# A change to a kernel

A Trainium2 kernel in raw Bass. Each change is traced through the code before it is run; then its result is given, and at the end why.

## The inputs

The reference program's inputs, by name, type and shape:

~~~text
x: float32 [2, 512, 1024]
ctx_4096: float32 [2, 1024, 1024]
g_xattn: float32 [2]
g_ffn: float32 [2]
L0_xattn_x1_scale: float32 [1]
L0_xattn_x1_zp: float32 [1]
L0_xattn_x2_scale: float32 [1]
L0_xattn_x2_zp: float32 [1]
L0_ffn_W_org: float32 [1024, 1024]
L0_ffn_lora_down: float32 [8, 1024, 64]
L0_ffn_lora_up: float32 [8, 64, 1024]
L0_ffn_lora_keys: float32 [8, 128]
L0_ffn_Wq: float32 [128, 1024]
L1_xattn_Wq: float32 [1024, 1024]
L1_xattn_Wk: float32 [1024, 256]
L1_xattn_Wv: float32 [1024, 256]
L1_xattn_Wo: float32 [1024, 1024]
L1_ffn_gate_w: float32 [1025, 3]
L1_ffn_gate_b: float32 [3]
L1_ffn_w1: float32 [3, 1024, 1024]
L1_ffn_b1: float32 [3, 1024]
L1_ffn_w2: float32 [3, 1024, 1024]
L1_ffn_b2: float32 [3, 1024]
~~~

## The kernel

This version passes the check below. Parts that the changes do not touch are left out, as marked.

~~~python
from contextlib import ExitStack
import numpy as np
import concourse.bass as bass
from concourse import mybir
F32 = mybir.dt.float32
BF16 = mybir.dt.bfloat16
I32 = mybir.dt.int32
ALU = mybir.AluOpType
ACT = mybir.ActivationFunctionType
AX = mybir.AxisListType
P = 128
B, S, D = 2, 512, 1024
SC = 1024
KT = D // P
TT = B * S // P
TB = S // P
# ... lines 17 to 20 left out
HEADS, KV_HEADS, HD = 32, 8, 32
REP = HEADS // KV_HEADS
KVD = KV_HEADS * HD
GROUPS = B * KV_HEADS
STEPS = REP * SC // P
EXPERTS, TOPK = 3, 2
SLOTS = B * TOPK
VISION = int(S * 0.3)
# ... lines 29 to 32 left out
WT_LAYOUT = [("kv", 4), ("down", 4), ("org", 8), ("up", 4), ("q", 8), ("o", 8)]
N_WT = sum(n for _, n in WT_LAYOUT)
WT_AT = {name: sum(n for _, n in WT_LAYOUT[:i]) for i, (name, _) in enumerate(WT_LAYOUT)}
# ... lines 36 to 38 left out
RING_E = 4
CHUNKS = [("T", 0, k) for k in range(KT)] + [("T", 1, 0), ("T", 1, 1)]
for _k in range(KT):
    CHUNKS += [("N", *divmod(2 * _k + j, KT)) for j in range(2)] + ([("T", 1, _k + 2)] if _k + 2 < KT else [])
RING = 6
CH0 = 2
# ... lines 45 to 64 stand in the diff
    return v[:, :].rearrange("p (k n) -> p k n", k=KT)
def xt_tile(xt, t, i):
    return per_tile(xt)[:, 4 * i:4 * i + 4, ds(t, P)]
def build(nc, x, ctx_nat, ctx_t, wts, lora_q, lora_keys, scalars, gate_w, w1, b1, w2, b2, out):
    with ExitStack() as ctx:
        def sb(name, shape, dt):
            return ctx.enter_context(nc.sbuf_tensor(name, shape, dt))
        def sem(name):
            return ctx.enter_context(nc.semaphore(name))
        X = sb("X", [P, TT * D], F32)
        XTh = sb("XTh", [P, KT * TT * P], BF16)
        XTl = sb("XTl", [P, KT * TT * P], BF16)
        R = [sb(f"R{i}", [P, KT * D], BF16) for i in range(6)]
        V = sb("V", [P, B * KT * KVD], F32)
        stage_w = [sb(f"stage_w{i}", [P, D], F32) for i in range(2)]
        stage_c = [sb(f"stage_c{i}", [P, D], F32) for i in range(2)]
        xn = [sb(f"xn{i}", [P, D], F32) for i in range(2)]
        identf = sb("identf", [P, P], F32)
        identb = sb("identb", [P, P], BF16)
        onesf = sb("onesf", [P, P], F32)
        onesb = sb("onesb", [P, P], BF16)
        zero = sb("zero", [P, 1], F32)
# ... lines 87 to 94 left out
        carrier = sb("carrier", [P, 1], F32)
        rterm = sb("rterm", [P, TT], F32)
        rowq = sb("rowq", [P, TT], F32)
        mean = sb("mean", [P, B, KT], F32)
        lq = sb("lq", [P, B], F32)
        keys = sb("keys", [P, E_LORA], F32)
# ... lines 101 to 109 stand in the diff
        b1t = sb("b1t", [P, EXPERTS * KT], F32)
        rowabs = sb("rowabs", [P, TT], F32)
        AM = sb("AM", [P, B, 2, TB], F32)
        AS = sb("AS", [P, B, 2], F32)
        rt = sb("rt", [P, B, 4], F32)
        rb = sb("rb", [P, B, EXPERTS], F32)
# ... lines 116 to 123 left out
        kv_h, kv_l = R[0][:, 0:half_r], R[0][:, half_r:]
        down_h, down_l = R[0][:, 0:half_r], R[0][:, half_r:]
        ct_h, ct_l = R[2], R[3]
        Q2 = [R[4], R[5]]
        XQ = XTl
        ring = [st[:, :] for st in stage_c] + [XTh[:, :].bitcast(F32)[:, i * D:(i + 1) * D] for i in range(RING - 2)]
        kb = [[R[1][:, b * half_r + i * 2 * SC:b * half_r + (i + 1) * 2 * SC] for i in range(2)] for b in range(B)]
        junk_q = R[1][:, half_r:half_r + D]
        CB = R[1][:, 0:half_r].bitcast(F32).rearrange("p (b n) -> p b n", b=B)
        org_h, org_l = R[2], R[3]
        up_h, up_l = R[1][:, 0:half_r], R[1][:, half_r:]
        HT_h, HT_l = R[4][:, 0:half_r], R[4][:, half_r:]
        LQW = R[5][:, 0:2 * KT * P].bitcast(F32)
# ... lines 137 to 147 stand in the diff
        rec, onat = xn[1][:, 0:S], xn[1][:, S:]
        w1_h, w1_l, w2_h, w2_l = R[0], R[1], R[2], R[3]
        hid = R[5][:, :].bitcast(F32)
        b2b = xn[0]
        eo = [xn[1][:, 0:HALF], xn[1][:, HALF:]]
        junk = V[:, 0:D // 2].bitcast(BF16)
        stage_e = stage_w + stage_c
        bank = [ctx.enter_context(nc.psum_tensor(f"bank{i}", [P, HALF], F32)) for i in range(8)]
        bank_b = [b[:, :].bitcast(BF16) for b in bank]
        k_scr = nc.dram_tensor("k_scr", [B, 2, KVD, SC], BF16, kind="Internal").ap()
        q_scr = nc.dram_tensor("q_scr", [KT, B, 2, P, S], BF16, kind="Internal").ap()
# ... lines 159 to 187 left out
        k_out = sem("k_out")
# ... lines 189 to 192 left out
        nat_mm = sem("nat_mm")
# ... lines 194 to 207 left out
        q_mm = sem("q_mm")
        q_hi = sem("q_hi")
        q_lo = sem("q_lo")
        q_out = [sem(f"q_out{i}") for i in range(4)]
        minus_row = sem("minus_row")
        qk_in = [sem(f"qk_in{i}") for i in range(3)]
        vs_done = sem("vs_done")
# ... lines 215 to 223 stand in the diff
        p_add = sem("p_add")
        one_mm = sem("one_mm")
        o_out = sem("o_out")
        sum_out = sem("sum_out")
        rec_done = sem("rec_done")
# ... lines 229 to 256 left out
        def _(sp):
            sp.dma_start(sc[:, :], scalars.to_broadcast([P, N_SC])).then_inc(const_in, 16)
            sp.dma_start(keys[:, :], lora_keys).then_inc(const_in, 16)
            sp.dma_start(gwf[:, :], gate_w).then_inc(const_in, 16)
            sp.dma_start(b1t[:, :], b1).then_inc(const_in, 16)
            def load_weights(first, count):
                for n in range(first, first + count):
                    if n >= 2:
                        sp.wait_ge(wt_done, n - 1)
                    sp.dma_start(stage_w[n % 2][:, :], wts[n]).then_inc(w_in[n % 2], 16)
            def load_context(count):
                for _ in range(count):
                    n = loaded[0]
                    loaded[0] += 1
                    if n >= RING:
                        sp.wait_ge(c_done, n - RING + 1)
                    kind, b, k = CHUNKS[n]
                    sp.dma_start(ring[n % RING], (ctx_t if kind == "T" else ctx_nat)[b, k]).then_inc(c_in[n % RING], 16)
            def load_x(t):
                sp.dma_start(X[:, t * D:(t + 1) * D], x[t]).then_inc(x_in[t], 16)
            loaded = [0]
            load_weights(WT_AT["kv"], 1)
            load_context(2)
            load_weights(WT_AT["kv"] + 1, 1)
# ... lines 281 to 283 left out
            load_weights(WT_AT["kv"] + 2, 1)
            load_context(1)
            load_x(2)
            load_weights(WT_AT["kv"] + 3, 1)
# ... lines 288 to 290 left out
            def keys_out(b):
                sp.wait_ge(k_lo, 4 * (b + 1))
                for part, src in enumerate(kb[b]):
                    sp.dma_start(k_scr[b, part].rearrange("(c p) s -> p c s", c=2),
                                 src.rearrange("p (c s) -> p c s", c=2)).then_inc(k_out, 16)
            load_context(RING)
            keys_out(0)
            load_context(len(CHUNKS) - loaded[0])
            load_weights(WT_AT["down"], 4)
            load_weights(WT_AT["org"], 2)
            keys_out(1)
            load_weights(WT_AT["org"] + 2, 4)
            sp.wait_ge(nat_mm, TT)
            sp.dma_start(LQW, lora_q).then_inc(lqw_in, 16)
            load_weights(WT_AT["org"] + 6, 2)
            load_weights(WT_AT["up"], 4)
            load_weights(WT_AT["q"], 8)
            def queries_out(b, c):
                sp.wait_ge(q_lo, KT * b + c + 1)
# ... lines 310 to 339 stand in the diff
                sp.reg_load(reg, idx[0:1, s:s + 1])
                return sp.snap(reg, min_val=0, max_val=EXPERTS - 1)
            def load_expert(n, w, e, first, last):
                for c in range(first, last):
                    if n + c - N_WT >= RING_E:
                        sp.wait_ge(wt_done, n + c - RING_E + 1)
                    sp.dma_start(stage_e[(n + c - N_WT) % RING_E][:, :],
                                 w[bass.ds(e, 1), c].rearrange("o p n -> (o p) n")).then_inc(expert_in(n + c)[0], 16)
            sp.wait_ge(wt_done, N_WT)
            sp.wait_ge(o_step, O_STEPS * GROUPS)
            sp.wait_ge(st_mm, STEPS * GROUPS)
            e = expert(0)
            load_expert(W1_N(0), w1, e, 0, KT)
            for s in range(SLOTS):
                load_expert(W1_N(s) + KT, w2, e, 0, RING_E)
                if s == 0:
                    sp.wait_ge(turned, 3 * TT - 1)
                else:
                    sp.wait_ge(eo_done, 2 * TB * s)
                sp.dma_start(b2b[:, :], b2[bass.ds(e, 1), :].to_broadcast([P, D])).then_inc(b2_in, 16)
# ... lines 360 to 363 left out
            sp.wait_ge(x_out, 16 * TT)
        @block.gpsimd
        def _(pool):
            pool.memset(zero[:, :], 0.0).then_inc(made, 1)
            pool.memset(identf[:, :], 0.0).then_inc(made, 1)
            pool.memset(onesf[:, :], 1.0).then_inc(made, 1)
            pool.wait_ge(made, 3)
            pool.affine_select(out=identf[:, :], in_=identf[:, :], compare_op=ALU.not_equal, fill=1.0, base=0,
                               pattern=[[-1, P]], channel_multiplier=1).then_inc(made, 1)
            def split(n, stage, hi, lo):
                pool.wait_ge(w_in[stage], 16 * ((n - stage) // 2 + 1) if isinstance(n, int) else 8 * n - 8 * stage + 16)
                pool.tensor_tensor(hi, stage_w[stage][:, :], zero[:, :].to_broadcast([P, D]), ALU.add).then_inc(wt_hi, 1)
                pool.wait_ge(wt_hi, n + 1)
                pool.tensor_tensor(lo, stage_w[stage][:, :], hi, ALU.subtract).then_inc(wt_done, 1)
            def split_group(name, hi, lo):
                first, count = WT_AT[name], dict(WT_LAYOUT)[name]
                with pool.Fori(0, count // 2) as i:
                    for j in range(2):
                        at_col = bass.ds(i * (2 * D) + j * D, D)
                        split(first + 2 * i + j, j, hi[:, at_col], lo[:, at_col])
            split_group("kv", kv_h, kv_l)
            pool.wait_ge(kv_step, B * KT)
            split_group("down", down_h, down_l)
            split_group("org", org_h, org_l)
            pool.wait_ge(k_out, 64)
            pool.wait_ge(x_pre, TT)
            split_group("up", up_h, up_l)
            pool.wait_ge(h_mm, B * JT)
# ... lines 392 to 405 stand in the diff
                    pool.wait_ge(pv_mm, KT * (g - 1))
                b, kv = divmod(g, KV_HEADS)
                src = V[:, b * KT * KVD:(b + 1) * KT * KVD].rearrange("p (t n) -> p t n", t=KT)
                pool.tensor_copy(VS[g % 2].rearrange("p (t n) -> p t n", t=KT), src[:, :, ds(kv, HD)]).then_inc(vs_done, 1)
            def divide(g):
                b, kv = divmod(g, KV_HEADS)
                cols = slice(kv * D + b * S, kv * D + (b + 1) * S)
                if g > 0:
                    pool.wait_ge(o_step, O_STEPS * g)
                pool.wait_ge(rec_done, 4 * (g + 1))
                pool.tensor_tensor(onat, o_raw[g % 2], rec, ALU.mult).then_inc(o_step, 1)
                pool.wait_ge(o_step, O_STEPS * g + 1)
# ... lines 418 to 426 stand in the diff
                    if 4 * g + j >= 2:
                        pool.wait_ge(one_mm, 4 * g + j - 1)
# ... lines 429 to 437 stand in the diff
            for n in range(N_WT, N_WT + 2 * KT * SLOTS):
                hi, lo = ((w1_h, w1_l), (w2_h, w2_l))[(n - N_WT) // KT % 2]
                cols = ds((n - N_WT) % KT, D)
                pool.wait_ge(ew_hi, n - N_WT + 1)
                pool.tensor_tensor(lo[:, cols], stage_e[(n - N_WT) % RING_E][:, :], hi[:, cols],
                                   ALU.subtract).then_inc(wt_done, 1)
        @block.tensor
        def _(pe):
# ... lines 446 to 489 left out
            def turn_quantised(t):
                if t >= 4:
                    pe.wait_ge(xq_t, t - 3)
                for k in range(KT):
                    mm = pe.transpose(bank_b[t % 4][:, k * P:(k + 1) * P], XQ[:, t * D + k * P:t * D + (k + 1) * P],
                                      identb[:, :])
# ... lines 496 to 506 left out
            def turn_behind(n, par, mean_too=False):
                pe.wait_ge(xn_done, TT + n + 1)
                pe.wait_ge(t_lo, 2 * n)
                for k in range(KT):
                    mm = pe.transpose(bank[4 + k // 4][:, (k % 4) * P:(k % 4 + 1) * P], xn[par][:, k * P:(k + 1) * P],
                                      identf[:, :])
                if mean_too:
                    for k in range(KT):
                        c = (n // TB) * KT + k
                        mm = pe.matmul(bank[6][:, c:c + 1], xn[par][:, k * P:(k + 1) * P], onesf[:, 0:1],
# ... lines 517 to 520 left out
            for t in range(TT):
# ... lines 522 to 528 left out
                mm.then_inc(nat_mm, 1)
# ... lines 530 to 539 left out
            def lora_hidden(u):
                b, j = divmod(u, JT)
                if u >= 4:
                    pe.wait_ge(h_lo, u - 3)
                for k in range(KT):
                    mm = triple([bank[u % 4][:, :]], down_h[:, k * ER + j * P:k * ER + (j + 1) * P],
                                down_l[:, k * ER + j * P:k * ER + (j + 1) * P],
                                [XTh[:, k * D + b * S:k * D + (b + 1) * S]], [XTl[:, k * D + b * S:k * D + (b + 1) * S]],
                                k == 0, k == KT - 1)
                mm.then_inc(h_mm, 1)
            pe.wait_ge(wt_done, WT_AT["org"])
# ... lines 551 to 560 left out
            def token_tile(m, t, par, w_h, w_l, lora):
                pe.wait_ge(x_up, 2 * (m - 1))
                outs = [bank[2 * par][:, :], bank[2 * par + 1][:, :]]
                for k in range(KT):
                    cols = bass.ds(k * D + t * P, P)
# ... lines 566 to 569 left out
                if lora:
                    for j in range(JT):
                        cols = bass.ds(j * D + t * P, P)
# ... lines 573 to 576 left out
                mm.then_inc(nat_mm, 1)
# ... lines 578 to 589 left out
            def query_item(item):
                b, c = divmod(item, KT)
                if item >= 4:
                    pe.wait_ge(q_lo, item - 3)
                for k in range(KT):
                    w, r = slice(k * D + c * P, k * D + (c + 1) * P), slice(b * S + k * D, b * S + k * D + S)
                    mm = triple([bank[Q_BANKS[item % 4]][:, :]], q_h[:, w], q_l[:, w], [XTh[:, r]], [XTl[:, r]],
                                k == 0, k == KT - 1)
                mm.then_inc(q_mm, 1)
            def first_queries():
                pe.wait_ge(wt_done, WT_AT["o"])
                pe.wait_ge(t_lo, 2 * (TT + TB))
                for item in range(Q_EARLY):
                    query_item(item)
            pe.wait_ge(h_lo, B * JT)
            pe.wait_ge(wt_done, WT_AT["q"])
            token_phase(TT, org_h, org_l, True, before_last=first_queries)
            pe.wait_ge(x_up, 4 * TT)
            def score_step(u):
                g, n = divmod(u, STEPS)
                h, qt, kh = n // 8, n // 2 % 4, n % 2
                if u >= 3:
# ... lines 612 to 624 stand in the diff
                                   start=first, stop=last)
                return mm
            def weigh(g, kt):
                pe.wait_ge(exp_done, STEPS * g + REP * (kt + 1))
                if kt == 0:
                    pe.wait_ge(vs_done, g + 1)
                    if g > 0:
                        pe.wait_ge(o_out, g)
                over_keys(bank[5], VS[g % 2][:, kt * HD:(kt + 1) * HD], PB[kt % 4], kt == 0,
                          kt == KT - 1).then_inc(pv_mm, 1)
            def total(g, j):
# ... lines 636 to 638 left out
                over_keys(bank[6], onesf[:, 0:HD], PS[j % 2], j == 0, j == KT // 2 - 1).then_inc(one_mm, 1)
            def loaded(g):
                pe.wait_ge(qk_in[g % 3], 96 * (g // 3 + 1))
            def group(g):
                for t in range(STEPS):
                    kt, h = divmod(t, REP)
                    for u in scores_at(STEPS * g + t):
# ... lines 646 to 661 stand in the diff
                        elif g > 0:
                            weigh(g - 1, KT - 1)
                    if t % 8 == 2:
                        if t > 10:
                            total(g, t // 8 - 2)
                        elif g > 0:
                            total(g - 1, KT // 2 - 2 + t // 8)
# ... lines 669 to 679 stand in the diff
            for g in range(GROUPS):
                group(g)
            def output_tile(t):
                m = 2 * TT + t
                pe.wait_ge(x_up, 2 * (m - 1))
                outs = [bank[2 * (t % 2)][:, :], bank[2 * (t % 2) + 1][:, :]]
# ... lines 686 to 691 left out
                mm.then_inc(nat_mm, 1)
# ... lines 693 to 708 left out
            pe.wait_ge(o_step, O_STEPS * KV_HEADS)
            pe.wait_ge(s_max, STEPS * GROUPS)
            output_tile(0)
            total(GROUPS - 1, KT // 2 - 2)
            weigh(GROUPS - 1, KT - 1)
            total(GROUPS - 1, KT // 2 - 1)
# ... lines 715 to 721 stand in the diff
                turn(t - 1)
            pe.wait_ge(o_step, O_STEPS * GROUPS)
            output_tile(TB)
            turn(TB - 1)
            output_tile(TB + 1)
            gate_logits(0)
# ... lines 728 to 731 left out
            def hidden_tile(s, b, f):
                pe.wait_ge(act_done, KT * s + (f - 3))
                for k in range(KT):
                    if f == 0:
                        pe.wait_ge(wt_done, W1_N(s) + (k + 1))
                    cols = bass.ds(b * S + k * D, S)
# ... lines 738 to 744 left out
            def second_layer(s):
                for i in range(TB):
                    if not isinstance(s, int) or s > 0 or i >= 2:
                        pe.wait_ge(eo_done, 2 * TB * s + (2 * i - 2))
                    elif i == 0:
# ... lines 750 to 753 left out
                    for f in range(KT):
# ... lines 755 to 757 left out
                        cols = slice(f * S + i * P, f * S + (i + 1) * P)
# ... lines 759 to 763 left out
            for k in range(KT):
                pe.wait_ge(wt_done, W1_N(0) + k + 1)
                for f in range(4):
# ... lines 767 to 769 left out
                    mm = triple([bank[f][:, :]], w1_h[:, w], w1_l[:, w], [XTh[:, k * D:k * D + S]],
                                [XTl[:, k * D:k * D + S]], k == 0, k == KT - 1)
# ... lines 772 to 787 left out
        def _(act):
# ... lines 789 to 791 left out
            def chunk(n):
                kind, b, k = CHUNKS[n]
                act.wait_ge(c_in[n % RING], 16 * (n // RING + 1))
                if kind == "T":
                    if b == 1:
                        act.wait_ge(kv_step, k + 1)
                    act.activation(ct_h[:, k * D:(k + 1) * D], ring[n % RING], ACT.Copy).then_inc(c_act, 1)
# ... lines 799 to 804 left out
            def scale_x(t):
                act.wait_ge(xn_done, t + 1)
                act.activation(xn[t % 2][:, :], xn[t % 2][:, :], ACT.Identity, bias=sc[:, SC_Z1:SC_Z1 + 1],
                               scale=rs1[:, 0:1]).then_inc(xq_sc, 1)
            def row_sum(t):
# ... lines 810 to 812 left out
                act.activation(junk_q, XQ[:, t * D:(t + 1) * D], ACT.Copy, accum_out=rowq[:, t:t + 1]).then_inc(rowq_done, 1)
            def kv_out(b):
                act.wait_ge(kv_step, KT * (b + 1))
                for i in range(4):
                    act.activation(kb[b][0][:, i * HALF:(i + 1) * HALF], bank[i][:, :], ACT.Copy).then_inc(k_hi, 1)
                for i in range(2):
                    at_v = b * KT * KVD + i * HALF
                    act.activation(V[:, at_v:at_v + HALF], bank[4 + i][:, :], ACT.Copy).then_inc(v_act, 1)
# ... lines 821 to 835 left out
            for t in range(TT):
                act.wait_ge(xq_turned, t + 1)
                act.activation(per_tile(XTh)[:, :, t * P:(t + 1) * P],
                               bank_b[t % 4].rearrange("p (k n) -> p k n", k=KT), ACT.Copy).then_inc(xq_t, 1)
            def normalise(n, t, par, sums):
                root(n + TT, par)
                if sums:
                    act.wait_ge(xn_done, TT + n + 1)
                    act.wait_ge(abs_done, t + 1)
                    act.activation(junk, xn[par][:, :], ACT.Abs, accum_out=rowabs[:, t:t + 1]).then_inc(abs_done, 1)
                act.wait_ge(turned, n + 1)
                for i in range(2):
                    act.activation(xt_tile(XTh, t, i), bank[4 + i][:, :].rearrange("p (k n) -> p k n", k=4),
                                   ACT.Copy).then_inc(t_hi, 1)
# ... lines 850 to 855 left out
            act.activation(coef[0:1, 1, :], coef[0:1, 2, :], ACT.Exp, scale=float(K_LORA) ** -0.5).then_inc(co_exp, 1)
            act.wait_ge(cv_done, 2)
            for u in range(B * JT):
                b, j = divmod(u, JT)
                act.wait_ge(h_mm, u + 1)
# ... lines 861 to 869 stand in the diff
                    act.wait_ge(o_step, O_STEPS * (g - 2) + 1)
                act.activation(o_raw[g % 2], bank[5][:, :], ACT.Copy).then_inc(o_out, 1)
            def sums_out(g):
                act.wait_ge(one_mm, 4 * (g + 1))
                if g > 0:
                    act.wait_ge(rec_done, 4 * g)
                act.activation(p_sum, bank[6][:, :], ACT.Copy).then_inc(sum_out, 1)
            def exp_group(g):
                for t in range(STEPS):
                    kt, h = divmod(t, REP)
                    act.wait_ge(st_mm, STEPS * g + t + 1)
                    if h == 0 and KT * g + kt >= 4:
                        act.wait_ge(pv_mm, KT * g + kt - 3)
# ... lines 883 to 900 stand in the diff
                act.activation(qb_h[:, (item % 4) * S:(item % 4 + 1) * S], bank[Q_BANKS[item % 4]][:, :],
                               ACT.Copy).then_inc(q_hi, 1)
            for g in range(GROUPS):
                exp_group(g)
            outputs_out(GROUPS - 1)
            sums_out(GROUPS - 1)
            act.wait_ge(vs_done, GROUPS)
# ... lines 908 to 910 left out
            for s in range(SLOTS):
# ... lines 912 to 914 left out
                for e, func in enumerate((ACT.Tanh, ACT.Gelu, ACT.Silu)):
                    with act.If_eq(reg, e):
                        for f in range(KT):
# ... lines 918 to 920 left out
                            act.activation(hid[:, f * S:(f + 1) * S], bank[f % 4][:, :], func,
                                           bias=b1t[:, e * KT + f:e * KT + f + 1]).then_inc(act_done, 1)
                if s == 0:
                    act.wait_ge(rt_shifted, 1)
                    act.activation(G[:, :, :], L[:, :, :], ACT.Exp).then_inc(rt_exp, 1)
                if s % TOPK == TOPK - 1:
                    for t in range(b * TB, (b + 1) * TB):
                        act.wait_ge(x_fin, 2 * (TB * s + t - b * TB + 1))
                        act.dma_start(out[t], X[:, t * D:(t + 1) * D]).then_inc(x_out, 16)
        @block.vector
        def _(dve):
            dve.wait_ge(made, 4)
            dve.tensor_copy(identb[:, :], identf[:, :]).then_inc(madeb, 1)
# ... lines 934 to 939 left out
            dve.tensor_tensor(gwl[:, :], gwf[:, :], gwh[:, :], ALU.subtract).then_inc(qc_step, 1)
            dve.wait_ge(tg_done, 1)
            dve.tensor_tensor(qc[:, 0:1], sc[:, SC_S1:SC_S1 + 1], sc[:, SC_S2:SC_S2 + 1], ALU.mult).then_inc(qc_step, 1)
            dve.tensor_scalar(qc[:, 1:2], sc[:, SC_Z1:SC_Z1 + 1], -1.0, MID, ALU.mult, ALU.add).then_inc(qc_step, 1)
            dve.tensor_scalar(qc[:, 2:3], sc[:, SC_Z2:SC_Z2 + 1], -1.0, MID, ALU.mult, ALU.add).then_inc(qc_step, 1)
# ... lines 945 to 950 left out
            def chunk(n):
# ... lines 952 to 954 left out
                if kind == "T":
                    dve.tensor_tensor(ct_l[:, cols], ring[n % RING], ct_h[:, cols], ALU.subtract).then_inc(c_done, 1)
# ... lines 957 to 960 left out
            def statistics(n, xt, par):
# ... lines 962 to 969 left out
                dve.tensor_scalar(v[:, 0:1], mv[par][:, 1:2], EPS, None, ALU.add).then_inc(ln_step, 1)
            def apply(n, xt, par, free):
# ... lines 972 to 978 left out
                dve.tensor_scalar(v[:, 4:5], v[:, 3:4], -0.5, 1.5, ALU.mult, ALU.add).then_inc(ln_step, 1)
# ... lines 980 to 983 left out
                dve.tensor_scalar(xn[par][:, :], xt(None), mv[par][:, 0:1], v[:, 5:6], ALU.subtract,
                                  ALU.mult).then_inc(xn_done, 1)
            def clip_round(buf, dst, clip, n, done):
                dve.tensor_scalar(buf, buf, 0.0, QMAX, ALU.max, ALU.min).then_inc(clip, 1)
                dve.wait_ge(clip, n + 1)
                dve.tensor_scalar(dst, buf, MAGIC, MAGIC + MID, ALU.add, ALU.subtract).then_inc(done, 1)
# ... lines 990 to 992 left out
            def x_tile(t):
                return lambda h: X[:, t * D:(t + 1) * D] if h is None else X[:, t * D + h * HALF:t * D + (h + 1) * HALF]
            def quantise_x(t):
                dve.wait_ge(xq_sc, t + 1)
                clip_round(xn[t % 2][:, :], XQ[:, t * D:(t + 1) * D], xq_clip, t, xq_done)
            def kv_out(b):
# ... lines 999 to 1002 left out
                for i in range(4):
                    dve.wait_ge(k_hi, 4 * b + i + 1)
                    cols = slice(i * HALF, (i + 1) * HALF)
                    dve.tensor_tensor(kb[b][1][:, cols], bank[i][:, :], kb[b][0][:, cols], ALU.subtract).then_inc(k_lo, 1)
# ... lines 1007 to 1021 left out
            dve.tensor_scalar(rterm[:, :], rowq[:, :], qc[:, 5:6], qc[:, 4:5], ALU.add, ALU.mult).then_inc(rterm_done, 1)
            kv_out(1)
            dve.wait_ge(k_out, 32)
# ... lines 1025 to 1029 left out
            def lo_parts(n, t):
                for i in range(2):
                    dve.wait_ge(t_hi, 2 * n + (i + 1))
                    dve.tensor_tensor(xt_tile(XTl, t, i), bank[4 + i][:, :].rearrange("p (k n) -> p k n", k=4),
                                      xt_tile(XTh, t, i), ALU.subtract).then_inc(t_lo, 1)
            dve.wait_ge(rterm_done, 1)
            dve.wait_ge(cb_done, 4)
            for t in range(TT):
                xt = X[:, t * D:(t + 1) * D]
                dve.scalar_tensor_tensor(out=xt, in0=xt, scalar=rterm[:, t:t + 1], in1=CB[:, t // TB, :],
                                         op0=ALU.add, op1=ALU.add).then_inc(x_pre, 1)
                dve.wait_ge(x_pre, t + 1)
                dve.wait_ge(nat_mm, t + 1)
                for h in range(2):
                    xh = X[:, t * D + h * HALF:t * D + (h + 1) * HALF]
                    dve.scalar_tensor_tensor(out=xh, in0=bank[2 * (t % 2) + h][:, :], scalar=qc[:, 6:7], in1=xh,
                                             op0=ALU.mult, op1=ALU.add).then_inc(x_up, 1)
# ... lines 1047 to 1053 left out
            dve.tensor_scalar(mean[:, :, :].rearrange("p b k -> p (b k)"), bank[6][:, 0:B * KT], 1.0 / S, None,
# ... lines 1055 to 1060 left out
            def over_e(col):
                return coefs[0:1, col:col + B].rearrange("p (b o) -> p b o", o=1).to_broadcast([1, B, E_LORA])
            dve.tensor_reduce(coefs[0:1, 0:B], s5, AX.X, ALU.max).then_inc(co_step, 1)
            dve.wait_ge(co_step, 2)
            dve.tensor_tensor(c3[2], s5, over_e(0), ALU.subtract).then_inc(co_step, 1)
            dve.wait_ge(co_exp, 1)
            dve.tensor_reduce(coefs[0:1, B:2 * B], c3[1], AX.X, ALU.add).then_inc(co_step, 1)
# ... lines 1068 to 1076 left out
            for u in range(B * JT):
                b, j = divmod(u, JT)
                cols = slice(j * D + b * S, j * D + (b + 1) * S)
                dve.wait_ge(h_hi, u + 1)
                dve.scalar_tensor_tensor(out=HT_l[:, cols], in0=bank[u % 4][:, :], scalar=cvec[:, u:u + 1],
                                         in1=HT_h[:, cols], op0=ALU.mult, op1=ALU.subtract).then_inc(h_lo, 1)
            def token_phase(m0, gain, sums):
                with dve.Fori(0, TT // 2) as i:
                    for j in range(2):
                        t, m = 2 * i + j, 2 * i + (m0 + j)
                        dve.wait_ge(nat_mm, m + 1)
                        for h in range(2):
                            xh = X[:, bass.ds(t * D + h * HALF, HALF)]
                            dve.scalar_tensor_tensor(out=xh, in0=bank[2 * j + h][:, :], scalar=gain, in1=xh,
                                                     op0=ALU.mult, op1=ALU.add).then_inc(x_up, 1)
# ... lines 1092 to 1096 left out
                        normalise(m + TT, lambda h, t=t: X[:, bass.ds(t * D, D)] if h is None
                                  else X[:, bass.ds(t * D + h * HALF, HALF)], j, free)
                        lo_parts(m, t)
            token_phase(TT, tg[:, 2:3], False)
            def invert(g, quarter):
                cols = slice(quarter * S // 4, (quarter + 1) * S // 4)
                if quarter == 0:
                    dve.wait_ge(sum_out, g + 1)
                    if g > 0:
                        dve.wait_ge(o_step, O_STEPS * (g - 1) + 1)
                dve.reciprocal(rec[:, cols], p_sum[:, cols]).then_inc(rec_done, 1)
            def maximum(u):
# ... lines 1109 to 1141 stand in the diff
                m = 2 * TT + t
                dve.wait_ge(nat_mm, m + 1)
                for h in range(2):
                    xh = X[:, t * D + h * HALF:t * D + (h + 1) * HALF]
                    dve.scalar_tensor_tensor(out=xh, in0=bank[2 * (t % 2) + h][:, :], scalar=tg[:, 1:2], in1=xh,
                                             op0=ALU.mult, op1=ALU.add).then_inc(x_up, 1)
# ... lines 1148 to 1150 left out
                def free():
# ... lines 1152 to 1154 left out
                    elif t == 1:
                        dve.wait_ge(o_step, O_STEPS * GROUPS)
                    else:
                        dve.wait_ge(st_mm, STEPS * GROUPS)
                apply(m + TT, x_tile(t), t % 2, free)
            def last_reciprocals():
                for quarter in range(4):
                    invert(GROUPS - 1, quarter)
# ... lines 1163 to 1167 left out
            def absolute_sums(b):
# ... lines 1169 to 1175 left out
                dve.tensor_tensor(AM[:, b, 1, :], rowabs[:, tiles], AM[:, b, 0, :], ALU.subtract).then_inc(am_done, 1)
            def choose_experts(b):
                tiles = slice(b * TB, (b + 1) * TB)
                dve.wait_ge(as_mm, b + 1)
                nxt(dve.tensor_reduce(AS[:, b, :], bank[7][:, b * 2 * TB:(b + 1) * 2 * TB].rearrange("p (a t) -> p a t", t=TB),
                                      AX.X, ALU.add))
                nxt(dve.tensor_scalar(rt[:, b, 0:1], AS[:, b, 0:1], 1.0 / (VISION * D), 1e-8, ALU.mult, ALU.add))
                nxt(dve.reciprocal(rt[:, b, 1:2], rt[:, b, 0:1]))
                nxt(dve.tensor_scalar(rt[:, b, 2:3], AS[:, b, 1:2], 1.0 / ((S - VISION) * D), None, ALU.mult))
                nxt(dve.tensor_tensor(rt[:, b, 3:4], rt[:, b, 2:3], rt[:, b, 1:2], ALU.mult))
                nxt(dve.scalar_tensor_tensor(out=rb[:, b, :], in0=sc[:, SC_GL:SC_GL + EXPERTS], scalar=rt[:, b, 3:4],
                                             in1=sc[:, SC_GB:SC_GB + EXPERTS], op0=ALU.mult, op1=ALU.add))
                dve.wait_ge(lg_mm, b + 1)
                nxt(dve.tensor_tensor(L[:, tiles, :],
                                      bank[6][:, b * TB * EXPERTS:(b + 1) * TB * EXPERTS].rearrange("p (t e) -> p t e", e=EXPERTS),
                                      rb[:, b:b + 1, :].to_broadcast([P, TB, EXPERTS]), ALU.add))
# ... lines 1192 to 1196 left out
                nxt(dve.tensor_tensor(r[3], r[0], r[2], ALU.subtract))
                nxt(dve.tensor_scalar(r[3], r[3], 1.0, None, ALU.add))
                nxt(dve.tensor_tensor(r[4], r[1], r[2], ALU.add))
                for j in range(TOPK):
                    nxt(dve.tensor_scalar(r[5], r[3], float(j), None, ALU.is_equal))
                    nxt(dve.tensor_scalar(r[6], r[4], float(j), 2.0, ALU.is_equal, ALU.mult))
                    nxt(dve.tensor_tensor(idxf[0:1, b, j:j + 1], r[5], r[6], ALU.add))
                dve.tensor_copy(idx[0:1, b * TOPK:(b + 1) * TOPK], idxf[0:1, b, :]).then_inc(idx_done, 1)
            def over_experts(v):
                return v.rearrange("p (t o) -> p t o", o=1).to_broadcast([P, TT, EXPERTS])
            def shift_scores():
                nxt(dve.tensor_reduce(rv[:, 0, :], L[:, :, :], AX.X, ALU.max))
                dve.tensor_tensor(L[:, :, :], L[:, :, :], over_experts(rv[:, 0, :]), ALU.subtract).then_inc(rt_shifted, 1)
            def expert_shares():
                dve.wait_ge(rt_exp, 1)
                nxt(dve.tensor_reduce(rv[:, 1, :], G[:, :, :], AX.X, ALU.add))
# ... lines 1213 to 1220 left out
                nxt(dve.tensor_tensor(rv[:, 7, :], rv[:, 5, :], rv[:, 6, :], ALU.add))
                nxt(dve.tensor_scalar(rv[:, 7, :], rv[:, 7, :], 1e-8, None, ALU.add))
# ... lines 1223 to 1226 left out
            def weight_hi(n):
                m = n - N_WT
                landed, count = expert_in(n)
                dve.wait_ge(landed, count)
                dve.tensor_copy((w1_h, w2_h)[m // KT % 2][:, ds(m % KT, D)], stage_e[m % RING_E][:, :]).then_inc(ew_hi, 1)
# ... lines 1232 to 1238 left out
            dve.wait_ge(pv_mm, KT * GROUPS)
            dve.wait_ge(p_add, KT // 2 * GROUPS)
# ... lines 1241 to 1249 left out
            for s in range(SLOTS):
                b, j = divmod(s, TOPK)
# ... lines 1252 to 1256 left out
                for f in range(KT):
                    if f + ahead < KT:
                        weight_hi(W1_N(s) + KT + f + ahead)
                    cols = slice(f * S, (f + 1) * S)
# ... lines 1261 to 1263 left out
                    dve.tensor_tensor(HT_l[:, cols], hid[:, cols], HT_h[:, cols], ALU.subtract).then_inc(e_lo, 1)
# ... lines 1265 to 1267 left out
                for i in range(TB):
# ... lines 1269 to 1275 left out
                    for h in range(2):
                        hc = slice(h * HALF, (h + 1) * HALF)
                        xh = X[:, t * D + h * HALF:t * D + (h + 1) * HALF]
# ... lines 1279 to 1281 left out
                        dve.tensor_tensor(eo[h], bank[4 + 2 * (i % 2) + h][:, :], b2b[:, hc], ALU.add).then_inc(eo_done, 1)
                        dve.wait_ge(eo_done, u + 1)
                        dve.scalar_tensor_tensor(out=xh, in0=eo[h], scalar=TV[:, j * TT + t:j * TT + t + 1], in1=xh,
                                                 op0=ALU.mult, op1=ALU.add).then_inc(x_fin, 1)
# ... lines 1286 to 1325 left out
~~~

## The check

Each version is built for the chip and then run in the instruction-level simulator with its race detector on. The run must end, and the outputs must be finite and agree with the reference within bounds. A version can fail by a data race, a semaphore race, a deadlock, NaN or inf, wrong values, a read of memory that it has not written, or a refusal by the build. The simulator fills memory that was never written with NaN and refuses most reads of bytes that still belong to an earlier tile. The race detector takes semaphore waits and drains, with what follows from them, as order. Queue order serves between TensorE's matmuls and transposes, except in the row-tile case below; on another engine it does not order a compute instruction's write after an earlier compute instruction's read, whatever the distance. It also counts as data races, when nothing orders them, two engines on one PSUM bank and 32-partition quadrant, reads included; two matmuls from different row tiles of one tiling mode into one bank and quadrant; and two Pool instructions in which different Q7 cores both read or both write the same 16 partitions, the cores being counted from each operand's start partition. A wait on an engine's compute instruction covers its earlier compute instructions. Most reads of SBUF or PSUM bytes last written under another tensor's name are refused, padding included.

## Change 1, to the kernel above

~~~diff
--- before.py
+++ after.py
@@ -45,20 +45,24 @@
 Q_BANKS = (6, 7, 2, 3)
 Q_S = 4
 Q_EARLY = 2
-Q_TURN = {7: 0, 10: 1, 12: 2, 15: 3}
+Q_TURN = 14
+Q_KEYS = 3
+LEAD = 12
+ROWS = REP * TB
+TURN_AT = 24
+ROW_LO_AT = 26
+T_BANKS = (2, 3, 4)
 def scores_in(item):
-    return range(3 * (item - Q_S), min(3 * (item - Q_S) + 3, STEPS)) if item >= Q_S else range(0)
-LEAD = 8
-EVERY = STEPS // LEAD
-TURN_AT = {17: 0, 19: 1, 26: 2}
-LAST_TURN = 0
-NM_AFTER_ADD = {0: (0, 1), 1: (2,), 2: (3,)}
+    n, count = B * KT - Q_S, STEPS + LEAD
+    return range(count * (item - Q_S) // n, count * (item - Q_S + 1) // n) if item >= Q_S else range(0)
 def scores_at(step):
-    if step < STEPS:
-        return range(STEPS + step + step // EVERY, STEPS + step + step // EVERY + 1 + (step % EVERY == EVERY - 1))
     return range(step + STEPS + LEAD, min(step + STEPS + LEAD + 1, GROUPS * STEPS))
 def s_bank(u):
-    return (0, 1, 5 if u < STEPS else 7)[u % 3]
+    return (0, 1, 5 if u < STEPS + LEAD else 7)[u % 3]
+def t_bank(g, t):
+    return T_BANKS[(t + (g + 1 < GROUPS and t > TURN_AT)) % 3]
+def turn_bank(g):
+    return T_BANKS[(TURN_AT + 1) % 3] if g > 0 else T_BANKS[2]
 def ds(i, n):
     return bass.ds(i * n, n)
 def per_tile(v):
@@ -101,9 +105,10 @@
         coef = sb("coef", [1, 4, B * E_LORA], F32)
         coefs = sb("coefs", [1, 8], F32)
         cvec = sb("cvec", [P, B * JT], F32)
-        mxp = sb("mxp", [P, REP, TB, 2], F32)
-        mxc = sb("mxc", [P, REP, TB], F32)
-        nm = sb("nm", [P, REP, TB, 2], BF16)
+        mxp = [sb(f"mxp{i}", [P, REP, TB, 2], F32) for i in range(2)]
+        mxc = sb("mxc", [P, ROWS], F32)
+        row_h = sb("row_h", [ROWS, P], BF16)
+        row_l = sb("row_l", [ROWS, P], BF16)
         gwf = sb("gwf", [P, KT * EXPERTS], F32)
         gwh = sb("gwh", [P, KT * EXPERTS], BF16)
         gwl = sb("gwl", [P, KT * EXPERTS], BF16)
@@ -137,11 +142,10 @@
         q_h, q_l = R[0], R[5]
         qb_h, qb_l = R[4][:, 0:half_r], R[4][:, half_r:]
         o_h, o_l = R[2], R[3]
-        PB = [R[i // 2][:, :].bitcast(F32)[:, (i % 2) * REP * S:(i % 2 + 1) * REP * S] for i in range(4)]
-        QS = [stage_c[1][:, :].bitcast(BF16)] + [R[5][:, i * REP * S:(i + 1) * REP * S] for i in range(2)]
-        KS = [xn[0][:, S:].bitcast(BF16)] + [R[5][:, 2 * REP * S + i * SC:2 * REP * S + (i + 1) * SC] for i in range(2)]
-        at = 2 * REP * S + 2 * SC
-        VS = [R[5][:, at + i * 2 * KT * HD:at + (i + 1) * 2 * KT * HD].bitcast(F32) for i in range(2)]
+        PB = [R[5 * (i // 2)][:, :].bitcast(F32)[:, (i % 2) * REP * S:(i % 2 + 1) * REP * S] for i in range(4)]
+        QS = [R[1][:, i * REP * S:(i + 1) * REP * S] for i in range(3)]
+        KS = [R[1][:, 3 * REP * S + i * SC:3 * REP * S + (i + 1) * SC] for i in range(2)] + [stage_c[1][:, 0:S].bitcast(BF16)]
+        VS = [stage_c[1][:, S + i * KT * HD:S + (i + 1) * KT * HD] for i in range(2)]
         PS = [R[4][:, :].bitcast(F32)[:, i * REP * S:(i + 1) * REP * S] for i in range(2)]
         o_raw = [stage_c[0][:, i * S:(i + 1) * S] for i in range(2)]
         p_sum = xn[0][:, 0:S]
@@ -215,9 +219,10 @@
         s_mm = sem("s_mm")
         s_max = sem("s_max")
         mx_done = sem("mx_done")
-        nm_step = sem("nm_step")
         nm_turned = sem("nm_turned")
-        nm_row = sem("nm_row")
+        row_hi = sem("row_hi")
+        row_lo = sem("row_lo")
+        row_in = sem("row_in")
         st_mm = sem("st_mm")
         exp_done = sem("exp_done")
         pv_mm = sem("pv_mm")
@@ -310,30 +315,43 @@
                 for part, src in enumerate((qb_h, qb_l)):
                     sp.dma_start(q_scr[c, bass.ds(b, 1), part].rearrange("o p s -> (o p) s"),
                                  src[:, (c % 4) * S:(c % 4 + 1) * S]).then_inc(q_out[c % 4], 16)
-            def group_in(g):
+            def keys_in(g):
                 b, kv = divmod(g, KV_HEADS)
-                if g >= 3:
-                    sp.wait_ge(st_mm, STEPS * (g - 2))
+                for row, part in ((0, 0), (32, 1), (64, 0)):
+                    sp.dma_start(KS[g % 3][row:row + HD, :],
+                                 k_scr[b, part, ds(kv, HD), :]).then_inc(qk_in[g % 3], 16)
+            def queries_in(g):
+                b, kv = divmod(g, KV_HEADS)
                 for row, part in ((0, 0), (32, 0), (64, 1)):
                     sp.dma_start(QS[g % 3][row:row + HD, :].rearrange("p (h s) -> p h s", h=REP),
                                  q_scr[kv, b, part].rearrange("(h d) s -> d h s", h=REP)).then_inc(qk_in[g % 3], 16)
-                for row, part in ((0, 0), (32, 1), (64, 0)):
-                    sp.dma_start(KS[g % 3][row:row + HD, :],
-                                 k_scr[b, part, ds(kv, HD), :]).then_inc(qk_in[g % 3], 16)
-            for b in range(B):
-                for c in range(KT):
-                    queries_out(b, c)
-                    if c % 2 == 1:
-                        load_weights(WT_AT["o"] + (b * KT + c) // 2, 1)
-                    if b == 0 and c == 1:
-                        sp.wait_ge(k_out, 16 * 2 * B)
-                        sp.wait_ge(q_out[0], 16 * 2)
-                        group_in(0)
+            def rows_in(g):
+                sp.wait_ge(row_lo, g + 1)
+                for row, src in ((96, row_h), (97, row_l)):
+                    sp.dma_start(QS[g % 3][row:row + 1, :].rearrange("o (r n) -> o r n", r=ROWS),
+                                 src[:, :]).then_inc(row_in, 16)
+            sp.wait_ge(k_out, 16 * 2 * B)
+            sp.wait_ge(nat_mm, 2 * TT)
+            for g in range(Q_KEYS):
+                keys_in(g)
+            for item in range(B * KT):
+                b, c = divmod(item, KT)
+                if item == Q_TURN:
+                    rows_in(0)
+                queries_out(b, c)
+                if c % 2 == 1:
+                    load_weights(WT_AT["o"] + item // 2, 1)
+                if item < Q_KEYS:
+                    sp.wait_ge(q_out[c], 16 * 2)
+                    queries_in(item)
             for slot in range(4):
                 sp.wait_ge(q_out[slot], 16 * 2 * B * KT // 4)
-            sp.wait_ge(q_mm, B * KT)
             for g in range(1, GROUPS):
-                group_in(g)
+                rows_in(g)
+                if g + 2 < GROUPS:
+                    sp.wait_ge(st_mm, STEPS * g)
+                    queries_in(g + 2)
+                    keys_in(g + 2)
             reg = sp.alloc_register("expert_sp")
             def expert(s):
                 sp.wait_ge(idx_done, s // TOPK + 1)
@@ -392,14 +410,6 @@
             pool.wait_ge(lq_mm, 1)
             split_group("q", q_h, q_l)
             pool.wait_ge(nat_mm, 2 * TT)
-            def max_parts(u):
-                m = u % REP
-                pool.wait_ge(mx_done, u + 1)
-                pool.wait_ge(nm_turned, u - REP + 1)
-                pool.tensor_tensor(nm[:, m, :, 0], mxc[:, m, :], zero[:, :].to_broadcast([P, TB]),
-                                   ALU.add).then_inc(nm_step, 1)
-                pool.wait_ge(nm_step, 2 * u + 1)
-                pool.tensor_tensor(nm[:, m, :, 1], mxc[:, m, :], nm[:, m, :, 0], ALU.subtract).then_inc(nm_step, 1)
             split_group("o", o_h, o_l)
             def stage_values(g):
                 if g >= 2:
@@ -418,9 +428,10 @@
                 pool.tensor_tensor(XTh[:, cols], onat, zero[:, :].to_broadcast([P, S]), ALU.add).then_inc(o_step, 1)
                 pool.wait_ge(o_step, O_STEPS * g + 2)
                 pool.tensor_tensor(XTl[:, cols], onat, XTh[:, cols], ALU.subtract).then_inc(o_step, 1)
-            pool.wait_ge(q_mm, B * KT)
             stage_values(0)
             stage_values(1)
+            for slot in range(4):
+                pool.wait_ge(q_out[slot], 16 * 2 * B * KT // 4)
             for g in range(GROUPS):
                 for j in range(KT // 2):
                     pool.wait_ge(exp_done, STEPS * g + 2 * REP * (j + 1))
@@ -429,9 +440,6 @@
                     pool.tensor_tensor(PS[j % 2], PB[2 * j % 4], PB[2 * j % 4 + 1], ALU.add).then_inc(p_add, 1)
                     if j == 0 and 1 <= g < GROUPS - 1:
                         stage_values(g + 1)
-                    if g + 1 < GROUPS:
-                        for h in NM_AFTER_ADD.get(j, ()):
-                            max_parts(REP * (g + 1) + h)
                     if g > 0 and j == (1 if g == GROUPS - 1 else KT // 2 - 1):
                         divide(g - 1)
             divide(GROUPS - 1)
@@ -612,13 +620,11 @@
                     pe.wait_ge(s_max, u - 2)
                 pe.matmul(bank[s_bank(u)][:, :], QS[g % 3][0:96, h * S + qt * P:h * S + (qt + 1) * P],
                           KS[g % 3][0:96, kh * HALF:(kh + 1) * HALF], start=True, stop=True).then_inc(s_mm, 1)
-            def max_row(g, h):
-                pe.wait_ge(nm_step, 2 * (REP * g + h + 1))
-                if REP * g + h > 0:
-                    pe.wait_ge(nm_row, REP * g + h)
-                for qt in range(TB):
-                    mm = pe.transpose(bank_b[4][96:98, qt * P:(qt + 1) * P], nm[:, h, qt, :], identb[:, :])
-                mm.then_inc(nm_turned, 1)
+            def max_rows(g):
+                pe.wait_ge(mx_done, g + 1)
+                if g > 0:
+                    pe.wait_ge(exp_done, STEPS * (g - 1) + TURN_AT - 1)
+                pe.transpose(bank[turn_bank(g)][0:ROWS, 0:P], mxc[:, :], identf[:, :]).then_inc(nm_turned, 1)
             def over_keys(out_bank, weights, probs, first, last):
                 for h in range(REP):
                     mm = pe.matmul(out_bank[h * HD:(h + 1) * HD, :], weights, probs[:, h * S:(h + 1) * S],
@@ -646,16 +652,17 @@
                         if u % STEPS == 0:
                             loaded(u // STEPS)
                         score_step(u)
-                    if t < REP:
-                        pe.wait_ge(nm_row, REP * g + t + 1)
-                    if STEPS * g + t >= 2:
-                        pe.wait_ge(exp_done, STEPS * g + t - 1)
-                    pe.matmul(bank[2 + t % 2][:, :], KS[g % 3][0:98, kt * P:(kt + 1) * P],
+                    if t == 0:
+                        pe.wait_ge(row_in, 32 * (g + 1))
+                    turning = g + 1 < GROUPS and t > TURN_AT
+                    if turning and t == TURN_AT + 3:
+                        pe.wait_ge(row_lo, g + 2)
+                    elif STEPS * g + t >= 3:
+                        pe.wait_ge(exp_done, STEPS * g + t - (1 if turning and t < TURN_AT + 3 else 2))
+                    pe.matmul(bank[t_bank(g, t)][:, :], KS[g % 3][0:98, kt * P:(kt + 1) * P],
                               QS[g % 3][0:98, h * S:(h + 1) * S], start=True, stop=True).then_inc(st_mm, 1)
-                    if g > 0 and t == LAST_TURN:
-                        max_row(g, REP - 1)
-                    if g + 1 < GROUPS and t in TURN_AT:
-                        max_row(g + 1, TURN_AT[t])
+                    if g + 1 < GROUPS and t == TURN_AT:
+                        max_rows(g + 1)
                     if t % 4 == 2:
                         if t > 4:
                             weigh(g, t // 4 - 1)
@@ -669,11 +676,12 @@
             for item in range(Q_EARLY, B * KT):
                 if item == Q_S:
                     pe.wait_ge(t_lo, 4 * TT)
-                    loaded(0)
                 for n in scores_in(item):
+                    if n % STEPS == 0:
+                        loaded(n // STEPS)
                     score_step(n)
-                if item in Q_TURN:
-                    max_row(0, Q_TURN[item])
+                if item == Q_TURN:
+                    max_rows(0)
                 query_item(item)
             pe.wait_ge(q_lo, B * KT)
             pe.wait_ge(minus_row, 3)
@@ -715,7 +723,6 @@
             output_tile(1)
             pe.wait_ge(o_out, GROUPS)
             pe.wait_ge(sum_out, GROUPS)
-            pe.wait_ge(nm_row, REP * GROUPS)
             turn(0)
             for t in range(2, TB):
                 output_tile(t)
@@ -861,9 +868,11 @@
                 act.activation(HT_h[:, j * D + b * S:j * D + (b + 1) * S], bank[u % 4][:, :], ACT.Copy,
                                scale=cvec[:, u:u + 1]).then_inc(h_hi, 1)
             normalise_all(TT, False)
-            def row_out(g, h):
-                act.wait_ge(nm_turned, REP * g + h + 1)
-                act.activation(QS[g % 3][96:98, h * S:(h + 1) * S], bank_b[4][96:98, 0:S], ACT.Copy).then_inc(nm_row, 1)
+            def row_out(g):
+                act.wait_ge(nm_turned, g + 1)
+                if g > 0:
+                    act.wait_ge(row_in, 32 * g)
+                act.activation(row_h[:, :], bank[turn_bank(g)][0:ROWS, 0:P], ACT.Copy).then_inc(row_hi, 1)
             def outputs_out(g):
                 act.wait_ge(pv_mm, KT * (g + 1))
                 if g >= 2:
@@ -883,18 +892,16 @@
                         act.wait_ge(p_add, (KT * g + kt - 4) // 2 + 1)
                     act.activation(PB[kt % 4][:, h * S:(h + 1) * S], bank[2 + t % 2][:, :], ACT.Exp,
                                    scale=float(HD) ** -0.5).then_inc(exp_done, 1)
-                    if g > 0 and t == LAST_TURN:
-                        row_out(g, REP - 1)
-                    if g + 1 < GROUPS and t in TURN_AT:
-                        row_out(g + 1, TURN_AT[t])
+                    if g + 1 < GROUPS and t == TURN_AT:
+                        row_out(g + 1)
                     if g > 0 and t == 3:
                         outputs_out(g - 1)
                     if g > 0 and t == 12:
                         sums_out(g - 1)
             act.wait_ge(nat_mm, 2 * TT)
             for item in range(B * KT):
-                if item in Q_TURN:
-                    row_out(0, Q_TURN[item])
+                if item == Q_TURN:
+                    row_out(0)
                 act.wait_ge(q_mm, item + 1)
                 if item >= 4:
                     act.wait_ge(q_out[item % 4], 32 * (item // 4))
@@ -1109,33 +1116,39 @@
                 head, n = divmod(u, 8)
                 m = head % REP
                 dve.wait_ge(s_mm, u + 1)
-                dve.tensor_reduce(mxp[:, m, n // 2, n % 2:n % 2 + 1], bank[s_bank(u)][:, :],
+                if n == 0 and m == 0 and head >= 2 * REP:
+                    dve.wait_ge(mx_done, head // REP - 1)
+                dve.tensor_reduce(mxp[head // REP % 2][:, m, n // 2, n % 2:n % 2 + 1], bank[s_bank(u)][:, :],
                                   AX.X, ALU.max).then_inc(s_max, 1)
-                if n == 7:
+                if u % STEPS == STEPS - 1:
+                    g = u // STEPS
                     dve.wait_ge(s_max, u + 1)
-                    if head >= REP:
-                        dve.wait_ge(nm_step, 2 * (head - REP + 1))
-                    dve.tensor_reduce(mxc[:, m, :], mxp[:, m, :, :], AX.X, ALU.max).then_inc(mx_done, 1)
-                    if head < REP:
-                        dve.wait_ge(mx_done, head + 1)
-                        dve.tensor_copy(nm[:, m, :, 0], mxc[:, m, :]).then_inc(nm_step, 1)
-                        dve.wait_ge(nm_step, 2 * head + 1)
-                        dve.tensor_tensor(nm[:, m, :, 1], mxc[:, m, :], nm[:, m, :, 0],
-                                          ALU.subtract).then_inc(nm_step, 1)
-            dve.memset(KS[0][96:98, :], -1.0).then_inc(minus_row, 1)
+                    if g > 0:
+                        dve.wait_ge(nm_turned, g)
+                    dve.tensor_reduce(mxc[:, :], mxp[g % 2][:, :, :, :].rearrange("p h t k -> p (h t) k"),
+                                      AX.X, ALU.max).then_inc(mx_done, 1)
+            def row_lows(g):
+                dve.wait_ge(row_hi, g + 1)
+                if g > 0:
+                    dve.wait_ge(row_in, 32 * g)
+                dve.tensor_tensor(row_l[:, :], bank[turn_bank(g)][0:ROWS, 0:P], row_h[:, :],
+                                  ALU.subtract).then_inc(row_lo, 1)
+            for ks in KS:
+                dve.memset(ks[96:98, :], -1.0).then_inc(minus_row, 1)
             for item in range(B * KT):
                 for n in scores_in(item):
                     maximum(n)
+                if item == Q_TURN:
+                    row_lows(0)
                 cols = slice((item % 4) * S, (item % 4 + 1) * S)
                 dve.wait_ge(q_hi, item + 1)
                 dve.tensor_tensor(qb_l[:, cols], bank[Q_BANKS[item % 4]][:, :], qb_h[:, cols], ALU.subtract).then_inc(q_lo, 1)
-            dve.wait_ge(q_mm, B * KT)
-            for ks in KS[1:]:
-                dve.memset(ks[96:98, :], -1.0).then_inc(minus_row, 1)
             for g in range(GROUPS):
                 for t in range(STEPS):
                     for u in scores_at(STEPS * g + t):
                         maximum(u)
+                    if g + 1 < GROUPS and t == ROW_LO_AT:
+                        row_lows(g + 1)
                     if g > 0 and t >= STEPS // 2 and t % 4 == 2:
                         invert(g - 1, t // 4 - 4)
             def output_norm(t, after_statistics):
~~~

### Trace

1. The hunks in order.
 - Constants: `Q_TURN` becomes 14, `LEAD` 12, `TURN_AT` 24, `ROW_LO_AT` 26. `T_BANKS = (2, 3, 4)`, `t_bank` and `turn_bank` are new, and `scores_in`, `scores_at` and `s_bank` change.
 - Buffers: `mxp` becomes a pair, `mxc` is flattened to [P, 32], `row_h` and `row_l` replace `nm`.
 - Aliases: `PB` moves to R[0] and R[5], `QS` and two `KS` to R[1], the third `KS` and `VS` to `stage_c[1]`.
 - Semaphores: `nm_step` and `nm_row` go; `row_hi`, `row_lo`, `row_in` arrive.
 - SP: `group_in` splits into `keys_in`, `queries_in`, `rows_in`.
 - Pool: `max_parts` is removed, and the `q_mm` wait becomes waits on `q_out`.
 - PE: `max_row` becomes `max_rows`, and the second scores go to `bank[t_bank(g, t)]`.
 - ACT: `row_out` copies to `row_h`; the exp loop loses its old row calls.
 - DVE: `maximum` makes one reduction into `mxc` per group, `row_lows` is new, the `-1.0` memsets move before the query loop.

2. Early score schedule. `count` = 32 + 12 = 44 and n = 16 - 4 = 12. `scores_in(4)` is range(0, 3), `scores_in(9)` is range(18, 22), `scores_in(15)` is range(40, 44). `scores_at(0)` starts at 0 + 32 + 12 = 44, so the sequence has no gap. `s_bank` uses bank 5 as the third bank up to u = 43 and bank 7 afterwards. Banks 6, 7, 2, 3 belong to the query items, which do not use 5, and PE waits for `t_lo` 4 * TT at item 4, before the first score.

3. Can the row turn of group 0 deadlock? Score 31 is in `scores_in(12)`, range(29, 33), so `mx_done` reaches 1 before item 14. PE at item 14 runs `max_rows(0)`, ACT runs `row_out(0)` before its copy of item 14, and DVE runs `row_lows(0)` after its maxima. SP reaches `rows_in(0)` before `queries_out` of item 14 and waits on `row_lo` 1, which depends on none of that item's stores. Scores 32 to 43 need `loaded(1)`, that is `queries_in(1)`, issued once `q_out[1]` has 32 at item 1. The cycle does not form.

4. Layout of the rows. `mxc` column is h*4 + qt. For group 0 the transpose gives bank 4 rows 0 to 31 of 128 columns, all float32 with `identf`. `rows_in` lays row r at columns r*128 of one partition of `QS`, equal to h*512 + qt*128, as `score_step` slices the queries. `KS` rows 96 and 97 hold -1.0 from the three memsets, and `pe.wait_ge(minus_row, 3)` stands before the group loop. Written bytes exist before the 98-row read.

5. Aliases. `QS` takes 3 * 2048 = 6144 columns of R[1] and `KS` 2 * 1024 more: 8192 in all, exactly KT * D. SP waits `nat_mm` 2 * TT before the first loads, which covers the `up` weights' readers in R[1]. `VS` takes columns 512 to 1023 of `stage_c[1]`, clear of the third `KS`. `PB` sits on `q_h` and `q_l`; exp starts only after `st_mm`, which follows the last query matmul and `q_lo` of 16 on PE. These close.

6. Reloads inside the loop. At g, SP waits `st_mm` 32*g and then writes `QS[(g + 2) % 3]`, which is the buffer of group g - 1. Its last second-score matmul is number 32*g, so the reuse is covered. `row_h` and `row_l` are rewritten only after `row_in` 32*g. `mxc` is rewritten after `nm_turned` g. All ordered.

7. Second scores, writer side. PE issues `pe.matmul(bank[t_bank(g, t)][:, :], ...)`. For g = 0: t = 0 goes to bank 2, t = 1 to bank 3, t = 2 to bank 4, t = 3 to bank 2, t = 4 to bank 3. The wait is `exp_done` ≥ 32*g + t - 2 for t ≥ 3, so t = 3 waits for 1, t = 4 for 2. This fits a reader that walks the same three banks: the exp of t - 3 must have finished.

8. Second scores, reader side. Is the ACT line moved to three banks? In the ACT hunk the line is printed without a mark: `act.activation(PB[kt % 4][:, h * S:(h + 1) * S], bank[2 + t % 2][:, :], ACT.Exp,`. It still alternates 2, 3, 2, 3. t = 0 reads bank 2 and t = 1 bank 3, both right. t = 2 reads bank 2, whereas PE put its scores in bank 4. t = 3 reads bank 3, whereas PE wrote bank 2.

9. Does any wait order the accesses? The exp of t = 2 starts after `st_mm` 3 and reads bank 2 on all partitions. PE's matmul t = 3 writes bank 2 on all partitions after `exp_done` 1, which covers only the exp of t = 0. Between them on PE lie `score_step(46)` and `score_step(47)`, which wait on `s_max` from DVE, and for g = 0 no `weigh` or `total` runs at t = 2. `maximum` waits on `s_mm`, not on ACT, so nothing transitive passes through the exp of t = 2. ACT for its part waits for `st_mm` 3, not 4. Neither access waits for the other.

10. The same pair recurs. The exp of t = 3 reads bank 3, and PE t = 4 writes bank 3 after `exp_done` 2 only. A middle trip, t = 12: exp reads bank 2, PE t = 12 and t = 15 write bank 2, and t = 14 writes bank 4. The phases keep drifting. The Trainium skill's PSUM page says that a TensorE write and a ScalarE read of one bank and quadrant at once is a collision which the hardware does not arbitrate. The row turn in bank 3 at t = 24 is spaced for the three-bank walk, so it too relies on a reader that does not exist.

11. Values would also be wrong: exp of t = 2 would take the scores of t = 0 (or of t = 3), and the same index at other steps corrupts probabilities of all heads. Those of t = 2 remain finite.

12. Weighing. The unordered pair in steps 8 and 9 occurs in the first group at t = 2 and 3, on every schedule, with no semaphore path between PE and ACT. The wrong values come from the same stale index but show only later. No earlier deadlock or unwritten read was found: bank 2 was written before its first exp. The forecast is a race on PSUM bank 2 between the second-score matmul and the exp.

Verdict before the run: it fails with a data race (chance of passing: 3 in 100).

### Result

The version failed with a data race.

~~~text
PsumBankConflict: PSUM bank conflict (core 0): Activation READ(bank2) and the earlier PE WRITE(bank2) both use PSUM bank 2, partitions 0-31, and nothing orders them: the earlier instruction is PE instruction #2208 and engine Activation is only synchronized with PE instructions through #2206.
Prior Instruction I-3720 :  PE Matmult wait:S[exp_done]>=1 out=[dt.float32@bank2_set:[[512, 128], [1, 512]]] in=[dt.bfloat16@R1_set+1536:[[8192, 98], [1, 512]], dt.bfloat16@R1_set+6144:[[8192, 98], [1, 128]]] start_tensor_calc=True stop_tensor_calc=True tile_size=(128, 128) tile_position=(0, 0)  update:S[st_mm]++1
Current Instruction I-9101 : ACT Activation wait:S[st_mm]>=3 out=[dt.float32@R0_set+1024:[[4096, 128], [1, 512]]] in=[dt.float32@bank2_set:[[512, 128], [1, 512]], 0, 0.1767766952966369, 0] func=ActivationFunctionType.Exp  update:S[exp_done]++1
~~~

## Trying a fix

Step 8 of the trace found it. In the message I-3720, PE #2208 after exp_done>=1, is the write for t = 3; I-9101, ACT after st_mm>=3, is the exp of t = 2. The reader must use `t_bank(g, t)`, which also follows the shift after `TURN_AT`.

~~~diff
--- before.py
+++ after.py
@@ -891,5 +891,5 @@
                         act.wait_ge(pv_mm, KT * g + kt - 3)
                         act.wait_ge(p_add, (KT * g + kt - 4) // 2 + 1)
-                    act.activation(PB[kt % 4][:, h * S:(h + 1) * S], bank[2 + t % 2][:, :], ACT.Exp,
+                    act.activation(PB[kt % 4][:, h * S:(h + 1) * S], bank[t_bank(g, t)][:, :], ACT.Exp,
                                    scale=float(HD) ** -0.5).then_inc(exp_done, 1)
                     if g + 1 < GROUPS and t == TURN_AT:
~~~

Reader and writer now name one bank for every t. The existing waits cover each reuse: t = 25 and 26 wait for exps 23 and 24, t = 27 waits for the row turn's readers in bank 3, and the next group's t = 0 follows the exp of t = 29. The remaining risk is a later fault in the loop that the early stop hid, such as a row reload or an expert-phase alias; the printed waits appear to cover these. Chance of passing: 88 in 100.

The patched version passed the check.

The pass confirms that reader and writer walk the same three banks without a race and that the values agree; the patched version was not run on a chip. It cures the fault: the exp now takes its own step's scores, where a stronger wait alone would have left them wrong. It gives up no overlap and no part of the change. The printed lines show no other reader to mend.

## Why change 1 failed

The deciding rule is the check's: two engines on one PSUM bank and quadrant need an order, reads included.

Before the change, PE wrote bank 3 at t = 3 after `exp_done` 2, so the exp of t = 1 had left that bank. Writer and reader both used `2 + t % 2`.

A chip would be harmed (not run): the Trainium skill's PSUM page says such a collision raises an error and spoils reads, and even without overlap the exp takes another step's scores.

The trace in hindsight. Steps 7 to 9 decided it.

Step 9 is false in "Between them on PE lie `score_step(46)` and `score_step(47)`": `score_step(46)` precedes the matmul of t = 2, so only `score_step(47)` lies between the matmuls of t = 2 and 3. That agrees with #2206 and #2208, which have one instruction between them, and leaves the finding intact.

Steps 1 and 4 miscount the rows: `ROWS = REP * TB` is 4 * 4 = 16, so `mxc` is [P, 16], not [P, 32], and the transpose fills rows 0 to 15 of the bank, not 0 to 31. The column layout in step 4 still holds. Step 7 states the wait too broadly: while a row turn is due, t = 25 and 26 wait for `exp_done` 32*g + t - 1 and t = 27 waits for `row_lo`. The pair at t = 2 and 3 is not touched by this.

Step 5's closing on the `up` weights' readers rested partly on left-out lines. The bank 3 turn hazard of step 10 and the wrong scores of step 11 go with the repaired line. The patched version's pass agrees with the closings of steps 2 to 6 in the simulator.

To carry over. When a change alters the order in which a producer walks its PSUM banks, or the wait before it reuses one, check that each consumer of those banks uses the same index, and pair each write with the read its wait counts.
